# A change to a kernel

A Trainium2 kernel in raw Bass. Each change is traced through the code before it is run; then its result is given, and at the end why.

## The inputs

From the reference program:

~~~python
kernel_name = 'mk_conv_seq_d2_conv_nhwc128_r4_c4fa64'
~~~

The reference program's inputs, by name, type and shape:

~~~text
x: float32 [1, 64, 64, 32]
L0_conv_tm_ln_in_w: float32 [2, 32]
L0_conv_tm_ln_in_b: float32 [2, 32]
L0_conv_tm_ap_w: float32 [2, 32, 32]
L0_conv_tm_ap_b: float32 [2, 32]
L0_conv_tm_ag_w: float32 [2, 32, 32]
L0_conv_tm_ag_b: float32 [2, 32]
L0_conv_tm_bp_w: float32 [2, 32, 32]
L0_conv_tm_bp_b: float32 [2, 32]
L0_conv_tm_bg_w: float32 [2, 32, 32]
L0_conv_tm_bg_b: float32 [2, 32]
L0_conv_tm_g_w: float32 [2, 32, 32]
L0_conv_tm_g_b: float32 [2, 32]
L0_conv_tm_lnout_w: float32 [2, 32]
L0_conv_tm_lnout_b: float32 [2, 32]
L0_conv_tm_zo_w: float32 [2, 32, 32]
L0_conv_tm_zo_b: float32 [2, 32]
L0_conv_ta_ln_w: float32 [2, 32]
L0_conv_ta_ln_b: float32 [2, 32]
L0_conv_ta_q_w: float32 [2, 32, 128]
L0_conv_ta_k_w: float32 [2, 32, 128]
L0_conv_ta_v_w: float32 [2, 32, 128]
L0_conv_ta_b_w: float32 [2, 32, 4]
L0_conv_ta_g_w: float32 [2, 32, 128]
L0_conv_ta_g_b: float32 [2, 128]
L0_conv_ta_o_w: float32 [2, 128, 32]
L0_conv_ta_o_b: float32 [2, 32]
L0_conv_pt_ln_w: float32 [32]
L0_conv_pt_ln_b: float32 [32]
L0_conv_pt_1_w: float32 [32, 128]
L0_conv_pt_1_b: float32 [128]
L0_conv_pt_2_w: float32 [128, 32]
L0_conv_pt_2_b: float32 [32]
L1_conv_w1: float32 [32, 8]
L1_conv_b1: float32 [8]
L1_conv_gamma: float32 [8]
L1_conv_beta: float32 [8]
L1_conv_mean: float32 [8]
L1_conv_var: float32 [8]
L1_conv_w2: float32 [8, 200]
L1_conv_b2: float32 [200]
~~~

## The kernel

This version passes the check below. Parts that the changes do not touch are left out, as marked.

~~~python
from contextlib import ExitStack
import concourse.bass as bass
from concourse import mybir
ALU = mybir.AluOpType
ACT = mybir.ActivationFunctionType
F32 = mybir.dt.float32
F32R = mybir.dt.float32r
AX_X = mybir.AxisListType.X
N = 64
C = 32
GB = 128 // C
RB = N // GB
F = RB * N
HALF = F // 2
HB = RB // 2
H = 4
# ... lines 17 to 21 left out
PW = N + 2 * PAD
# ... lines 23 to 29 left out
for _n in ("pt_w", "pt_b", "pt_b2", "fold_tm0", "fold_tm1", "fold_pt", "bn_b1", "bn_gamma", "bn_beta", "bn_mean", "bn_var",
           "tm0_gb", "tm1_gb", "ta0_gb", "ta1_gb",
           "eps5", "eps5x16", "eps3", "mask_g0", "mask_g1", "lo_z", "lo_w", "lo_q", "lo_pair", "lo_row"):
# ... lines 33 to 35 left out
TAW = 2 * 128 + GB * H + C
CONST = ("center", "mean", "ident", "bdscale", "pair")
def build_program(nc, z_rows, z_cols, vecs, consts, selrow, tm_w, tm_rows, ta_w, ta_qk, pt_w, inv_w1, inv_w2, out):
    with ExitStack() as ctx:
        def sb(name, cols, dt=F32, parts=128):
# ... lines 41 to 47 stand in the diff
        def shared(name):
            for norm in NORMS:
                if name == norm + "_xn":
                    return "ln_xn", 2 * [n for n in NORMS if n not in LN_BIAS_FOLDED].index(norm)
                if name.startswith(norm + "_"):
                    return "ln_" + name[len(norm) + 1:], 2 * NORMS.index(norm)
            for kind in ("tm", "ta"):
                if name[:2] == kind and name[2] in "01" and name[3] == "_":
                    return kind + name[3:], int(name[2]) * RAISES.get(name[4:], 2)
            return name, 0
        def sig(name):
            name = shared(name)[0]
            if name not in signals:
                signals[name] = ctx.enter_context(nc.semaphore(name))
            return signals[name]
        def at(name, count):
            return shared(name)[1] + count
        psum = ctx.enter_context(nc.psum_tensor("psum", [128, 8 * HALF], F32))
        bank = [psum[:, i * HALF:(i + 1) * HALF] for i in range(8)]
        z0R = sb("z0R", F)
        z0T = sb("z0T", F)
# ... lines 69 to 72 left out
        taw = sb("taw", 2 * TAW)
        ptw = sb("ptw", 4 * 128 + C)
        ivw1 = sb("ivw1", 128)
        def V(name):
            return vec[:, VEC[name]:VEC[name] + 1]
# ... lines 78 to 83 left out
        pairr = sb("pairr", 128, F32R)
        wyh = sb("wyh", 2 * H * 128)
        wohalf = sb("wohalf", 2 * C)
        identr = sb("identr", 128, F32R)
# ... lines 88 to 91 left out
        ab = sb("ab", RB * 128)
        vals = sb("vals", 8 * HALF)
        gth = sb("gth", GB * F)
        og = sb("og", GB * F)
        braw = sb("braw", H * N)
        bhi = sb("bhi", H * N, F32R)
        bst = sb("bst", 2 * H * N, F32R)
        mx = sb("mx", 16 * 8, F32R)
        rsum = sb("rsum", 16 * 8)
        rinv = sb("rinv", 16 * 8)
        NE = 4
        soft = sb("soft", 8 * HALF)
        E_ = [soft[:, i * HALF:(i + 1) * HALF] for i in range(NE)]
        PN = [soft[:, i * HALF:(i + 1) * HALF] for i in (4, 5)]
        PT = [soft[:, i * HALF:(i + 1) * HALF] for i in (6, 7)]
        lnroom = sb("lnroom", 4 * F)
        sq, logv, rstd, xn = [[room[:, i * F:(i + 1) * F] for room in (lnroom, Y)] for i in range(4)]
        x = sb("x", F)
        y = sb("y", F)
        gate = sb("gate", F)
        gateR = sb("gateR", F)
        th = sb("th", F)
        xg = gateR
        abth = soft[:, 4 * HALF:5 * HALF]
# ... lines 116 to 122 stand in the diff
        z2R = sb("z2R", F)
        z2T, z4T, z3T = z0R, z0T, z1R
        perm = [vals[:, 0:F], vals[:, F:2 * F], gate]
        arrive = [vals[:, 2 * F:3 * F], vals[:, 3 * F:4 * F], z1T]
        qk = soft[0:32, 0:2 * 2 * H * 128]
        rowraw = gate[0:4, 0:4 * C]
# ... lines 129 to 131 left out
        hid = [og[:, i * HALF:(i + 1) * HALF] for i in range(8)]
        xpad = soft[:, 0:PH * PW]
        zr = x
        zhi = gateR[:, :].bitcast(F32R)
        zst = sb("zst", F, F32R)
        NPROD, NSUM = 8, 4
        prod = [gth[:, i * F:(i + 1) * F] for i in range(4)] + [vals[:, i * F:(i + 1) * F] for i in range(4)]
# ... lines 139 to 145 stand in the diff
            return ap.rearrange("p (n r g) -> p n g r", n=HB, g=GB)
        def sorted_cols(ap):
            return ap.rearrange("p (n g r) -> p n g r", n=HB, g=GB)
        xpad_v = xpad[:, :].rearrange("p (a b) -> p a b", b=PW)
        def window(ch, dr, dn):
            r0 = PAD + HB * ch + dr
            return xpad_v[:, r0:r0 + HB, PAD + dn:PAD + dn + N]
        def rows8(ap):
            return ap.rearrange("p (a b) -> p a b", b=N)
        AB_BANKS = ((4, 5, 6, 7), (0, 1, 2, 3))
        T_ORDER = (0, 2, 1, 3)
        def unit_parts(b):
            return bank[b].rearrange("p (r a k) -> p r a k", a=2, k=C)
        TILES = 16
        LAG_T, LAG_A, LAG_G, LAG_OUT = 3, 4, 5, 6
# ... lines 161 to 175 stand in the diff
            return buf.rearrange("p (n r) -> p n r", r=RB)[:, :, 4 * m:4 * m + 4]
        TAP_ORDER = sorted(range(TAPS), key=lambda p: (p % KS != PAD, p))
        HEAD_SINGLES, PAIRS = 1, 12
        SUMS = [(i,) for i in range(HEAD_SINGLES)]
# ... lines 180 to 183 left out
        def kern_banks(i):
            return psum[:, (2 + 2 * (i % 3)) * HALF:(4 + 2 * (i % 3)) * HALF]
# ... lines 186 to 201 left out
        def _(sp):
            for ch in range(2):
                sp.dma_start(half(z0R, ch), z_rows[:, ch * HALF:(ch + 1) * HALF]).then_inc(sig(f"in_z0R_{ch}"), 16)
            sp.dma_start(tmw[:, 0:768], tm_w[:, 0:768]).then_inc(sig("in_tmw"), 16)
            sp.dma_start(z0T[:, :], z_cols).then_inc(sig("in_z0T"), 16)
            sp.wait_ge(sig("in_tmw"), at("in_tmw", 16))
            sp.dma_start(cst[:, 256:], consts[:, 256:]).then_inc(sig("in_const"), 16)
            sp.dma_start(tmw[:, 768:], tm_w[:, 768:]).then_inc(sig("in_tmw1"), 16)
            sp.dma_start(ptw[:, :], pt_w).then_inc(sig("in_ptw"), 16)
            sp.wait_ge(sig("tm0_ab"), at("tm0_ab", 8))
            sp.dma_start(taw[:, :], ta_w).then_inc(sig("in_taw"), 16)
            sp.dma_start(ivw1[:, :], inv_w1).then_inc(sig("in_ivw1"), 16)
            sp.dma_start(qk[:, :], ta_qk).then_inc(sig("in_qk"), 16)
            sp.dma_start(ivw2raw, inv_w2).then_inc(sig("in_ivw2"), 16)
            def relayout(i, name):
                sp.wait_ge(sig(f"{name}_permuted"), at(f"{name}_permuted", 1))
                sp.dma_start(hop[i][:, :], perm[i][:, :]).then_inc(sig(f"{name}_hop"), 16)
                sp.wait_ge(sig(f"{name}_hop"), at(f"{name}_hop", 16))
                for g in range(GB):
                    sp.dma_start(arrive[i][g * C:(g + 1) * C, :].rearrange("c (s f) -> c s f", s=GB),
                                 hop[i][:, g * RB * RB:(g + 1) * RB * RB].rearrange("(s c) f -> c s f", s=GB),
                                 ).then_inc(sig(f"{name}_arrived"), 16)
# ... lines 224 to 238 stand in the diff
            for ch in range(2):
                sp.wait_ge(sig("inv_result"), at("inv_result", ch + 1))
                sp.dma_start(out[:, ch * HALF:(ch + 1) * HALF], half(res, ch)).then_inc(sig("stored"), 16)
            sp.wait_ge(sig("stored"), at("stored", 32))
        @block.gpsimd
        def _(pool):
            pool.memset(selraw[:, :], 0.0).then_inc(sig("sel_zero"), 1)
            pool.wait_ge(sig("sel_zero"), at("sel_zero", 1))
            for ch in range(2):
                pool.dma_start(selraw[2 * ch:2 * ch + 2, N * ch:N * ch + N], selrow[:, 0:N]).then_inc(sig("in_rows"), 16)
# ... lines 249 to 255 left out
            def settle(i, name, dst, is_gate=False):
# ... lines 257 to 259 left out
                if is_gate:
                    op = pool.tensor_scalar(dst, src, 0.5, 0.5, ALU.mult, ALU.add)
# ... lines 262 to 268 left out
            def attention(st):
                def opened(ch):
                    for g in range(GB):
                        pool.wait_ge(sig(f"{st}_g_act"), at(f"{st}_g_act", GB * ch + g + 1))
                        part = gth[:, g * F + ch * HALF:g * F + (ch + 1) * HALF]
                        pool.tensor_scalar(part, part, 1.0, 1.0, ALU.mult, ALU.add).then_inc(sig(f"{st}_opened"), 1)
                opened(0)
                for t in range(1, TILES + LAG_G):
                    if t <= TILES:
                        u = t - 1
                        pool.wait_ge(sig(f"{st}_rinv"), at(f"{st}_rinv", u + 1))
                        if u >= 2:
                            pool.wait_ge(sig(f"{st}_ptrans"), at(f"{st}_ptrans", u - 1))
                        pool.tensor_tensor(
                            PN[u % 2][:, :].rearrange("p (a k) -> p a k", k=N),
# ... lines 284 to 290 stand in the diff
                        m, g = tile_of(u)
                        pos = slice(g * F + 4 * m * N, g * F + 4 * (m + 1) * N)
                        if u < TILES - 1:
                            pool.wait_ge(sig(f"{st}_opened"), at(f"{st}_opened", GB * (m // 2) + g + 1))
                            pool.wait_ge(sig(f"{st}_avout"), at(f"{st}_avout", u + 1))
                            pool.tensor_tensor(og[:, pos], gth[:, pos], avout[u % 2], ALU.mult).then_inc(sig(f"{st}_og"), 1)
            permute(2, "z2", z2R, "tm1_z")
            settle(2, "z2", z2T)
            attention("ta0")
            attention("ta1")
            pool.wait_ge(sig("ta1_probs"), at("ta1_probs", TILES))
            pool.memset(xpad[:, :], 0.0).then_inc(sig("xpad_zero"), 1)
            for i in range(PAIRS):
# ... lines 304 to 307 left out
                pool.tensor_tensor(psums[i % NSUM], prod[SUMS[j][0] % NPROD], prod[SUMS[j][1] % NPROD], ALU.add).then_inc(sig("inv_sum"), 1)
        @block.scalar
        def _(act):
            def squares(name):
                src, dst, sset, cb, vb, w, eps = LN[name]
                for ch in range(2):
                    act.wait_ge(sig(f"{name}_centered"), at(f"{name}_centered", ch + 1))
                    nc.scalar.activation(half(sq[sset], ch), bank[cb[ch]][:, :], ACT.Square).then_inc(sig(f"{name}_sq"), 1)
            def log_variance(name, ch):
                src, dst, sset, cb, vb, w, eps = LN[name]
                act.wait_ge(sig(f"{name}_var"), at(f"{name}_var", ch + 1))
                nc.scalar.activation(half(logv[sset], ch), bank[vb[ch]][:, :], ACT.Ln, bias=V(eps)).then_inc(sig(f"{name}_logv"), 1)
            def inverse_deviation(name, ch):
                sset = LN[name][2]
                act.wait_ge(sig(f"{name}_logv"), at(f"{name}_logv", ch + 1))
                nc.scalar.activation(half(rstd[sset], ch), half(logv[sset], ch), ACT.Exp, scale=-0.5).then_inc(sig(f"{name}_rstd"), 1)
# ... lines 324 to 340 left out
            nc.scalar.activation(bnscale[:, 0:1], V("bn_var"), ACT.Ln, bias=V("eps3")).then_inc(sig("bn_log"), 1)
# ... lines 342 to 359 left out
            def t_out(st):
                for b in (0, 1):
# ... lines 362 to 365 left out
                    nc.scalar.activation(tP[:, :].rearrange("m (n g c) -> m c g n", g=GB, c=C)[:, 8 * b:8 * b + 8],
                                         bank[b][0:64, :].rearrange("m (c g n) -> m c g n", c=8, g=GB),
                                         ACT.Copy).then_inc(sig(f"{st}_tP_act"), 1)
            def t_back(st):
                act.wait_ge(sig(f"{st}_ttr"), at(f"{st}_ttr", 1))
                nc.scalar.activation(sorted_cols(half(tB, 0)), raw_cols(bank[6][:, :]), ACT.Copy).then_inc(sig(f"{st}_tB_act"), 1)
# ... lines 372 to 385 left out
            nc.scalar.preload_act_table_set("natural_log_exp_and_others")
            t_out("tm1")
            t_back("tm1")
# ... lines 389 to 404 stand in the diff
                                             ACT.Copy).then_inc(sig(f"{st}_v_act"), 1)
                def gate(ch, g):
                    act.wait_ge(sig(f"{st}_gates"), at(f"{st}_gates", GB * ch + g + 1))
                    nc.scalar.activation(gth[:, g * F + ch * HALF:g * F + (ch + 1) * HALF], bank[GBANKS[ch][g]], ACT.Tanh,
                                         bias=halfgb[:, 2 + s:3 + s], scale=0.5).then_inc(sig(f"{st}_g_act"), 1)
                def exponentials(t):
                    act.wait_ge(sig(f"{st}_lowered"), at(f"{st}_lowered", t + 1))
                    if t >= NE:
                        act.wait_ge(sig(f"{st}_probs"), at(f"{st}_probs", t - NE + 1))
                    nc.scalar.activation(E_[t % NE], bank[t % 4], ACT.Exp).then_inc(sig(f"{st}_exp"), 1)
                def transposed_out(u):
# ... lines 416 to 418 left out
                    nc.scalar.activation(PT[u % 2], bank[T_BANK], ACT.Copy).then_inc(sig(f"{st}_PT"), 1)
                def values_out(u):
                    act.wait_ge(sig(f"{st}_av"), at(f"{st}_av", u + 1))
                    if u >= 2:
# ... lines 423 to 437 stand in the diff
            attention("ta1", 1)
            layer_norm("pt_ln", False)
            act.wait_ge(sig("folded"), 1)
# ... lines 441 to 444 left out
            for ch in range(2):
                act.wait_ge(sig("inv_zproj"), at("inv_zproj", ch + 1))
                nc.scalar.activation(half(zr, ch), bank[2 + ch][:, :], ACT.Relu, bias=bnscale[:, 3:4],
                                     scale=bnscale[:, 2:3]).then_inc(sig("inv_zr"), 1)
            for ch in range(2):
                act.wait_ge(sig("inv_acc"), len(SUMS))
                nc.scalar.activation(half(res, ch), bank[ch][:, :], ACT.Copy).then_inc(sig("inv_result"), 1)
        @block.vector
        def _(dve):
            def layer_norm(name):
                src, dst, sset, cb, vb, w, eps = LN[name]
                if name in LN_BIAS_FOLDED:
                    for ch in range(2):
                        dve.wait_ge(sig(f"{name}_rstd"), at(f"{name}_rstd", ch + 1))
                        nc.vector.scalar_tensor_tensor(half(dst, ch), bank[cb[ch]], V(w + "_w"), half(rstd[sset], ch),
                                                       ALU.mult, ALU.mult).then_inc(sig(f"{name}_x"), 1)
                    return
                for ch in range(2):
                    dve.wait_ge(sig(f"{name}_rstd"), at(f"{name}_rstd", ch + 1))
                    nc.vector.tensor_tensor(half(xn[sset], ch), bank[cb[ch]][:, :], half(rstd[sset], ch),
                                            ALU.mult).then_inc(sig(f"{name}_xn"), 1)
                    dve.wait_ge(sig(f"{name}_xn"), at(f"{name}_xn", ch + 1))
                    nc.vector.tensor_scalar(half(dst, ch), half(xn[sset], ch), V(w + "_w"), V(w + "_b"),
                                            ALU.mult, ALU.add).then_inc(sig(f"{name}_x"), 1)
            nc.vector.memset(sq[0][:, 0:256], 0.0).then_inc(sig("blank"), 1)
            dve.wait_ge(sig("in_vec"), at("in_vec", 16))
            nc.vector.tensor_scalar(halfgb[:, :], vec[:, VEC["tm0_gb"]:VEC["tm0_gb"] + 4], 0.5, None, ALU.mult).then_inc(sig("halfgb"), 1)
# ... lines 472 to 475 left out
            nc.vector.scalar_tensor_tensor(rows[:, :], rowhi.bitcast(F32), V("lo_row")[0:4, :], rowraw[:, :],
                                           ALU.mult, ALU.add).then_inc(sig("rows_ready"), 1)
            layer_norm("tm0_ln")
            def score_weights():
                for s in range(2):
                    dve.wait_ge(sig("qk_product"), at("qk_product", s + 1))
                    nc.vector.tensor_tensor(wyh[:, s * 512:(s + 1) * 512].rearrange("p (h m) -> p h m", h=H),
                                            bank[6 + s][:, :].rearrange("p (h m) -> p h m", h=H),
                                            K("bdscale").unsqueeze(1).broadcast_to([128, H, 128]), ALU.mult).then_inc(sig("wyh_ready"), 1)
            def attention_constants():
                dve.wait_ge(sig("in_const"), at("in_const", 16))
                nc.vector.tensor_copy(pairr[:, :], K("pair")).then_inc(sig("pair_ready"), 1)
                nc.vector.tensor_copy(identr[:, :], K("ident")).then_inc(sig("pair_ready"), 1)
# ... lines 489 to 492 left out
            def other_weights():
                dve.wait_ge(sig("w2_hi"), at("w2_hi", 1))
                nc.vector.scalar_tensor_tensor(w2s[:, :], w2hi.bitcast(F32), V("lo_w"), ivw2raw,
                                               ALU.mult, ALU.add).then_inc(sig("w2_ready"), 1)
            def attention_weights():
# ... lines 498 to 503 left out
                nc.vector.tensor_tensor(bnscale[:, 0:1], V("bn_b1"), V("bn_mean"), ALU.subtract).then_inc(sig("bn_b"), 1)
                dve.wait_ge(sig("bn_b"), at("bn_b", 2))
                nc.vector.scalar_tensor_tensor(bnscale[:, 3:4], bnscale[:, 0:1], bnscale[:, 2:3], V("bn_beta"),
                                               ALU.mult, ALU.add).then_inc(sig("bn_ready"), 1)
            def ab_product(st):
                for hb in range(2):
                    for g in range(GB):
                        u = GB * hb + g
                        dve.wait_ge(sig(f"{st}_abtanh"), at(f"{st}_abtanh", u + 1))
                        nc.vector.scalar_tensor_tensor(
                            ab[:, :].rearrange("p (r g k) -> p r g k", g=GB, k=C)[:, HB * hb:HB * hb + HB, g, :],
                            abth[:, (u % 2) * 256:(u % 2) * 256 + 256].rearrange("p (r k) -> p r k", k=C), 1.0,
                            unit_parts(AB_BANKS[hb][g])[:, :, 0, :], ALU.add, ALU.mult).then_inc(sig(f"{st}_ab"), 1)
            def tm_rest(st, s, g, zres, znew, others, weights):
# ... lines 518 to 521 left out
                if st == "tm0":
                    dve.wait_ge(sig("bias_products"), 1)
                    nc.vector.tensor_tensor(folded[:, :], bank[7][:, 0:3], vec[:, VEC["fold_tm0"]:VEC["fold_tm0"] + 3],
                                            ALU.add).then_inc(sig("folded"), 1)
                dve.wait_ge(sig(f"{st}_ttr"), at(f"{st}_ttr", 2))
                nc.vector.tensor_copy(sorted_cols(half(tB, 1)), raw_cols(bank[7][:, :])).then_inc(sig(f"{st}_tB_dve"), 1)
# ... lines 528 to 531 left out
                if st == "tm0":
                    for ch in range(2):
                        dve.wait_ge(sig("tm0_gtanh"), at("tm0_gtanh", ch + 1))
                        nc.vector.tensor_scalar(half(gate, ch), half(th, ch), 0.5, 0.5, ALU.mult, ALU.add).then_inc(sig("tm0_gate"), 1)
# ... lines 536 to 541 left out
                for ch in range(2):
                    dve.wait_ge(sig(f"{st}_zo"), at(f"{st}_zo", ch + 1))
                    nc.vector.scalar_tensor_tensor(half(upd, ch), bank[6 + ch][:, :], folded[:, s:s + 1], half(g, ch),
                                                   ALU.add, ALU.mult).then_inc(sig(f"{st}_upd"), 1)
                for ch in range(2):
                    dve.wait_ge(sig(f"{st}_upd"), at(f"{st}_upd", ch + 1))
                    nc.vector.tensor_tensor(half(znew, ch), half(upd, ch), half(zres, ch), ALU.add).then_inc(sig(f"{st}_z"), 1)
            ab_product("tm0")
            tm_rest("tm0", 0, gate, z0T, z1T, (), involution_weights)
# ... lines 551 to 553 left out
            def attention(st, s, zres, znew, others, part_of):
# ... lines 555 to 557 left out
                def residual(m):
                    for name in others if m == 0 else ():
                        dve.wait_ge(sig(name), at(name, 1))
                    dve.wait_ge(sig(f"{st}_oproj"), at(f"{st}_oproj", m + 1))
                    src = bank[OUT_BANK][:, 0:256]
                    if part_of is cols_of:
# ... lines 564 to 581 stand in the diff
                                              bank[VBANKS[ch][g]]).then_inc(sig(f"{st}_v_dve"), 1)
                def maximum(t):
# ... lines 584 to 600 stand in the diff
                        pos = slice(g * F + 4 * m * N, g * F + 4 * (m + 1) * N)
                        dve.wait_ge(sig(f"{st}_opened"), at(f"{st}_opened", 8))
                        dve.wait_ge(sig(f"{st}_av"), at(f"{st}_av", TILES))
                        nc.vector.tensor_tensor(
                            og[:, pos].rearrange("p (i a q) -> p a i q", i=2, a=2),
                            gth[:, pos].rearrange("p (i a q) -> p a i q", i=2, a=2), av_pairs(), ALU.mult).then_inc(sig(f"{st}_og"), 1)
                    if t >= LAG_OUT and (t - LAG_OUT) % GB == GB - 1:
                        residual((t - LAG_OUT) // GB)
            attention_weights()
            attention("ta0", 0, z2T, z3T, ("z2_settled",), cols_of)
            attention("ta1", 1, z3T, z4T, (), rows_of)
            layer_norm("pt_ln")
            def relu(n):
                dve.wait_ge(sig("pt_hproj"), at("pt_hproj", n + 1))
                nc.vector.tensor_scalar(hid[n], bank[4 + n % 4], folded[:, 2:3], 0.0, ALU.add, ALU.max).then_inc(sig("pt_hdve"), 1)
            def padded_result(ch):
                dve.wait_ge(sig("xpad_zero"), at("xpad_zero", 1))
                dve.wait_ge(sig("pt_hused"), at("pt_hused", ch + 1))
                nc.vector.scalar_tensor_tensor(window(ch, 0, 0), rows8(bank[ch][:, :]), V("pt_b2"), rows8(half(z4T, ch)),
                                               ALU.add, ALU.add).then_inc(sig("pt_z"), 1)
# ... lines 621 to 626 left out
            for ch in range(2):
                dve.wait_ge(sig("inv_zr"), at("inv_zr", ch + 1))
                nc.vector.tensor_copy(half(zhi, ch), half(zr, ch)).then_inc(sig("inv_zhi"), 1)
                dve.wait_ge(sig("inv_zhi"), at("inv_zhi", ch + 1))
                nc.vector.scalar_tensor_tensor(half(zst, ch), half(zhi, ch).bitcast(F32), V("lo_z"), half(zr, ch),
                                               ALU.mult, ALU.add).then_inc(sig("inv_zst"), 1)
            for i, p in enumerate(TAP_ORDER):
# ... lines 634 to 644 left out
                nc.vector.scalar_tensor_tensor(rows8(prod[i % NPROD]), rows8(kern_banks(i)),
                                               vec[:, VEC["b2"] + p:VEC["b2"] + p + 1],
                                               xpad_v[:, p % KS:p % KS + RB, p // KS:p // KS + N],
                                               ALU.add, ALU.mult).then_inc(sig("inv_prod"), 1)
        @block.tensor
        def _(pe):
            mm = nc.tensor.matmul
# ... lines 652 to 654 left out
            def centre(name, waits):
                src, dst, sset, cb, vb, w, eps = LN[name]
                for ch in range(2):
                    for who, count in waits[ch]:
                        pe.wait_ge(sig(who), at(who, count))
                    mm(bank[cb[ch]], K("center"), half(src, ch), start=name not in LN_OF_SUM, stop=True,
                       skip_group_check=True).then_inc(sig(f"{name}_centered"), 1)
# ... lines 662 to 679 left out
            def query_key_products():
                pe.wait_ge(sig("in_qk"), at("in_qk", 16))
                for s in range(2):
                    for h in range(H):
                        q0 = s * 1024 + h * 128
                        last = mm(bank[6 + s][:, h * 128:(h + 1) * 128], qk[:, q0:q0 + 128], qk[:, q0 + 512:q0 + 640], start=True, stop=True)
# ... lines 686 to 695 left out
            def ab_projections(st, s, hb):
# ... lines 697 to 699 left out
                for r in range(HB):
                    for ch in range(2):
                        for g in range(GB):
                            r0 = (HB * hb + r) * N
                            w0 = s * 768 + g * 128
                            w = tmw[C * g:C * g + C, w0:w0 + 128].rearrange("p (a h k) -> p a h k", h=2, k=C)[:, :, ch, :]
                            last = mm(bank[AB_BANKS[hb][g]][N * ch:N * ch + N, 2 * C * r:2 * C * r + 2 * C].rearrange("p (a k) -> p a k", k=C),
# ... lines 707 to 713 left out
            def triangle(st, lhs_kind, between):
                pe.wait_ge(sig(f"{st}_ab"), at(f"{st}_ab", 8))
                for c in [hf * CH + cc for cc in range(CH) for hf in range(2)]:
# ... lines 717 to 721 left out
                    last = mm(bank[c // 8][0:64, (c % 8) * N:(c % 8 + 1) * N].rearrange("p (g r) -> p g r", g=GB),
                              kept[:, :, lhs_kind * CH + cc], moved[:, :, :, (1 - lhs_kind) * CH + cc], start=True, stop=True)
                    if c % 8 == 7:
                        last.then_inc(sig(f"{st}_t"), 1)
            def triangle_back(st, s, in_gap):
                if st == "tm0":
# ... lines 728 to 731 left out
                    for tm in range(2):
                        mm(bank[7][:, tm:tm + 1], tmw[:, tm * 768 + 640:tm * 768 + 768], V(f"tm{tm}_lnout_b"), start=True, stop=True,
                           skip_group_check=True)
                    mm(bank[7][:, 2:3], ptw[0:C, 0:128], V("pt_b")[0:C, :], start=True, stop=True,
                       skip_group_check=True).then_inc(sig("bias_products"), 1)
# ... lines 737 to 741 left out
                for n in range(RB):
                    if n == HB:
                        pe.wait_ge(sig("folded"), 1)
                    last = nc.tensor.transpose(bank[6 + n // HB][:, (n % HB) * N:(n % HB + 1) * N],
                                               tP[:, n * 128:(n + 1) * 128], K("ident")[0:64, 0:64])
                    if n % HB == HB - 1:
                        last.then_inc(sig(f"{st}_ttr"), 1)
                layer_norm(f"{st}_lno", ([(f"{st}_tB_act", 1)], [(f"{st}_tB_dve", 1)]), 1)
                in_gap()
                for ch in range(2):
                    pe.wait_ge(sig(f"{st}_lno_x"), at(f"{st}_lno_x", ch + 1))
                    mm(bank[6 + ch][:, :], tmw[:, s * 768 + 640:s * 768 + 768], half(y, ch), start=True, stop=True).then_inc(sig(f"{st}_zo"), 1)
# ... lines 754 to 778 left out
            triangle_back("tm1", 1, in_gap)
            def attention(st, s, swap, ln_waits):
                w0 = s * TAW
                layer_norm(f"{st}_ln", ln_waits, 0 if s == 0 else None)
                if s == 0:
                    query_key_products()
# ... lines 785 to 801 stand in the diff
                            last = mm(bank[VBANKS[ch][g]][:, 128 * j:128 * j + 128], x[C * g:C * g + C, r * N:(r + 2) * N], taw[C * g:C * g + C, w0:w0 + 128],
                                      start=True, stop=True, skip_group_check=True)
                            if j == 3:
                                last.then_inc(sig(f"{st}_vproj"), 1)
                def gates(ch):
                    for g in range(GB):
                        mm(bank[GBANKS[ch][g]], taw[C * g:C * g + C, w0 + 128:w0 + 256], x[C * g:C * g + C, ch * HALF:(ch + 1) * HALF],
# ... lines 809 to 815 stand in the diff
                                m, g = tile_of(t)
                                r = 4 * m + 2 * i2 + a
                                last = mm(bank[t % 4][64 * i2:64 * i2 + 64, :].rearrange("p (h a k) -> p h a k", h=H, a=2)[:, :, a, :],
                                          x[C * g:C * g + C, r * N:(r + 1) * N],
                                          Y[C * g:C * g + C, :].rearrange("p (h f) -> p h f", h=H)[:, :, r * N:(r + 1) * N],
# ... lines 821 to 841 stand in the diff
                    pe.wait_ge(sig(f"{st}_og"), at(f"{st}_og", 4 * m + 4))
                    if m == 0:
                        pe.wait_ge(sig(f"{st}_g_act"), at(f"{st}_g_act", 6))
                    else:
                        pe.wait_ge(sig(f"{st}_znew"), at(f"{st}_znew", m))
                    for b in range(GB):
                        if swap:
                            q = og[:, :].rearrange("p (g r q) -> p q g r", g=GB, r=RB)[:, b * RB:(b + 1) * RB, :, 4 * m:4 * m + 4]
                        else:
                            q = rows_of(og[:, b * F:(b + 1) * F], m)
# ... lines 852 to 859 stand in the diff
                        else:
                            pe.wait_ge(sig(f"{st}_PT"), at(f"{st}_PT", u))
                        pe.wait_ge(sig(f"{st}_probs"), at(f"{st}_probs", u + 1))
                        for h in range(H):
# ... lines 864 to 874 stand in the diff
                        pe.wait_ge(sig(f"{st}_PT"), at(f"{st}_PT", u + 1))
                        if u == 0:
                            pe.wait_ge(sig(f"{st}_g_act"), at(f"{st}_g_act", 8))
                        else:
                            pe.wait_ge(sig(f"{st}_avout"), at(f"{st}_avout", u))
                        for i2 in range(2):
                            v0 = value_block(m, g, i2)
                            for a in range(2):
                                for h in range(H):
                                    last = mm(bank[AV_BANK + a][C * h:C * h + C, 64 * i2:64 * i2 + 64],
                                              vals[64 * a:64 * a + 64, v0 + C * h:v0 + C * h + C],
# ... lines 886 to 892 stand in the diff
                        out_projection((t - LAG_OUT) // GB)
            attention("ta0", 0, True, ([("tm1_upd", 1)], [("tm1_upd", 2)]))
            attention("ta1", 1, False, ([("ta0_znew", 4)], []))
            layer_norm("pt_ln", ([("ta1_znew", 2)], [("ta1_znew", 4)]))
            pe.wait_ge(sig("in_ptw"), at("in_ptw", 16))
            def hidden(ns):
                for n in ns:
# ... lines 900 to 902 left out
                    mm(bank[4 + n % 4], ptw[:, (n % 4) * 128:(n % 4 + 1) * 128], half(x, n // 4), start=True, stop=True,
                       ).then_inc(sig("pt_hproj"), 1)
            def second_layer(ch):
                pe.wait_ge(sig("pt_hact"), 2 * ch + 2)
                pe.wait_ge(sig("pt_hdve"), 2 * ch + 2)
                for g in range(GB):
                    last = mm(bank[ch][C * g:C * g + C, :], ptw[:, 512:512 + C], hid[4 * ch + g], start=True, stop=True,
                              skip_group_check=True)
                last.then_inc(sig("pt_hused"), 1)
# ... lines 912 to 915 left out
            for ch in range(2):
# ... lines 917 to 919 left out
                mm(rows8(bank[2 + ch][:, :]), ivw1[:, :], window(ch, 0, 0), start=True, stop=True).then_inc(sig("inv_zproj"), 1)
# ... lines 921 to 923 left out
            LAG = 2
            kern = 0
            for j in range(len(SUMS) + LAG):
                while kern < TAPS and (j >= len(SUMS) or kern <= SUMS[j][-1]):
# ... lines 928 to 930 left out
                    for ch in range(2):
                        pe.wait_ge(sig("inv_zst"), ch + 1)
                        last = mm(half(kern_banks(kern), ch), w2s[:, p * 128:(p + 1) * 128], half(zst, ch), start=True, stop=True)
                    last.then_inc(sig("inv_kern"), 1)
# ... lines 935 to 944 left out
                for ch in range(2):
                    last = mm(bank[ch], K("ident"), half(term, ch), start=(j == LAG), stop=(j == len(SUMS) + LAG - 1))
                last.then_inc(sig("inv_acc"), 1)
# ... lines 948 to 1028 left out
        args.append(nc.dram_tensor(name, v.shape, F32, kind="ExternalInput").ap())
# ... lines 1030 to 1033 left out
~~~

## The check

Each version is built for the chip and then run in the instruction-level simulator with its race detector on. The run must end, and the outputs must be finite and agree with the reference within bounds. A version can fail by a data race, a semaphore race, a deadlock, NaN or inf, wrong values, a read of memory that it has not written, or a refusal by the build. The simulator fills memory that was never written with NaN and refuses most reads of bytes that still belong to an earlier tile.

## Change 1, to the kernel above

~~~diff
--- before.py
+++ after.py
@@ -41,7 +41,7 @@
             return ctx.enter_context(nc.sbuf_tensor(name, [parts, cols], dt))
         signals = {}
         NORMS = ("tm0_ln", "tm0_lng", "tm0_lno", "tm1_ln", "tm1_lno", "ta0_ln", "ta1_ln", "pt_ln")
-        RAISES = {"abproj": 8, "abtanh": 8, "ab": 8, "t": 4, "tB_act": 1, "tB_dve": 1, "bhi": 1, "braw": 32, "bias_hop": 16,
+        RAISES = {"abproj": 8, "abtanh": 8, "ab": 8, "t": 4, "tB_act": 1, "tB_dve": 1, "bhi": 1, "bst": 1,
                   "yproj": 8, "y_act": 4, "y_dve": 4, "vproj": 8, "v_act": 4, "v_dve": 4, "gates": 8, "g_act": 8, "opened": 8, "znew": 4, "oproj": 4}
         RAISES.update({k: 16 for k in ("scores", "max", "lowered", "exp", "sum", "rinv", "probs", "ptrans", "PT", "av", "og")})
         RAISES["avout"] = 15
@@ -116,7 +116,6 @@
         tP = og[0:64, 0:2 * F]
         tB = og[:, 2 * F:3 * F]
         upd = og[:, 3 * F:4 * F]
-        brow = y[0:16, :]
         avout = [y[:, i * 256:(i + 1) * 256] for i in range(2)]
         z1T = sb("z1T", F)
         z1R = sb("z1R", F)
@@ -139,7 +138,6 @@
         psums = [lnroom[:, i * F:(i + 1) * F] for i in range(NSUM)]
         res = Y[:, 0:F]
         hop = [nc.dram_tensor(f"hop{i}", (128, F), F32, kind="Internal").ap() for i in range(3)]
-        bias_hop = [nc.dram_tensor(f"bias_hop{i}", (GB * H, F), F32, kind="Internal").ap() for i in range(2)]
         def half(buf, ch):
             return buf[:, ch * HALF:(ch + 1) * HALF]
         def raw_cols(ap):
@@ -161,15 +159,21 @@
         QUADS = 4
         def tile_of(t):
             return t // GB, t % GB
-        YBANKS = ((2, 3, 6, 7), (0, 1, 4, 5))
-        VBANKS = ((2, 3, 6, 7), (0, 1, 4, 5))
-        GBANKS = ((2, 3, 6, 7), (4, 5, 6, 7))
+        YBANKS = ((0, 1, 6, 7), (4, 5, 6, 7))
+        VBANKS = ((2, 3, 4, 5), (4, 5, 6, 7))
+        GBANKS = ((4, 5, 6, 7), (4, 5, 6, 7))
+        BIAS_BANK = 2
         T_BANK, OUT_BANK, AV_BANK = 4, 5, 6
         def value_block(m, g, i2):
             return ((m // 2) * GB + g) * HALF + ((m % 2) * 2 + i2) * 128
         def av_pairs():
             return psum[:, AV_BANK * HALF:(AV_BANK + 2) * HALF].rearrange("p (a f) -> p a f", a=2)[:, :, 0:128].rearrange(
                 "p a (i q) -> p a i q", i=2)
+        def bias_part(par):
+            return psum[64 * par:64 * par + 64, BIAS_BANK * HALF:(BIAS_BANK + GB) * HALF].rearrange("k (g f) -> k g f", g=GB)[
+                :, :, 0:HB * H].rearrange("k g (j h) -> k g j h", h=H)
+        def bias_rows(dup, par):
+            return braw[64 * dup:64 * dup + 64, :].rearrange("k (h g j a) -> k a g j h", h=H, g=GB, a=2)[:, par]
         def rows_of(buf, m):
             return buf[:, 4 * m * N:4 * (m + 1) * N]
         def cols_of(buf, m):
@@ -224,15 +228,6 @@
             relayout(0, "z1")
             relayout(1, "gate1")
             relayout(2, "z2")
-            def attention(st, s):
-                sp.wait_ge(sig(f"{st}_brow"), at(f"{st}_brow", 2))
-                sp.dma_start(bias_hop[s][:, :], brow).then_inc(sig(f"{st}_bias_hop"), 16)
-                sp.wait_ge(sig(f"{st}_bias_hop"), at(f"{st}_bias_hop", 16))
-                for part in range(2):
-                    sp.dma_start(braw[part * N:(part + 1) * N, :].rearrange("q (h k) -> q h k", h=H),
-                                 bias_hop[s].rearrange("(h g) (r k) -> (g r) h k", h=H, k=N)).then_inc(sig(f"{st}_braw"), 16)
-            attention("ta0", 0)
-            attention("ta1", 1)
             sp.wait_ge(sig("pt_z"), at("pt_z", 2))
             sp.dma_start(xpad_v[C:128, 0:PAD, :], xpad_v[0:128 - C, RB:RB + PAD, :]).then_inc(sig("halo"), 16)
             sp.dma_start(xpad_v[0:128 - C, PAD + RB:PH, :], xpad_v[C:128, PAD:2 * PAD, :]).then_inc(sig("halo"), 16)
@@ -284,7 +279,7 @@
                             E_[u % NE][:, :].rearrange("p (a k) -> p a k", k=N),
                             rinv[:, 8 * u:8 * u + 8].unsqueeze(2).broadcast_to([128, 8, N]), ALU.mult,
                         ).then_inc(sig(f"{st}_probs"), 1)
-                    if t == 4:
+                    if t == 3:
                         opened(1)
                     if t >= LAG_G:
                         u = t - LAG_G
@@ -389,16 +384,15 @@
             layer_norm("tm1_lno", False, loaded=True)
             def attention(st, s):
                 layer_norm(f"{st}_ln", loaded=s == 0)
-                for ch in range(2):
-                    act.wait_ge(sig(f"{st}_bproj"), at(f"{st}_bproj", ch + 1))
-                    nc.scalar.activation(brow[:, ch * HALF:(ch + 1) * HALF], bank[4 + ch][0:16, :],
-                                         ACT.Copy).then_inc(sig(f"{st}_brow"), 1)
-                for ch in range(2):
+                act.wait_ge(sig(f"{st}_bproj"), at(f"{st}_bproj", 2))
+                for par in range(2):
+                    nc.scalar.activation(bias_rows(par, par), bias_part(par), ACT.Copy).then_inc(sig(f"{st}_b_act"), 1)
+                def factors_out(ch):
                     for h in (0, 2):
                         act.wait_ge(sig(f"{st}_yproj"), at(f"{st}_yproj", 4 * ch + h + 1))
                         nc.scalar.activation(half(Y[:, h * F:(h + 1) * F], ch), bank[YBANKS[ch][h]],
                                              ACT.Copy).then_inc(sig(f"{st}_y_act"), 1)
-                for ch in range(2):
+                def values_from(ch):
                     for g in (0, 2):
                         act.wait_ge(sig(f"{st}_vproj"), at(f"{st}_vproj", 4 * ch + g + 1))
                         nc.scalar.activation(vals[:, (4 * ch + g) * HALF:(4 * ch + g + 1) * HALF], bank[VBANKS[ch][g]],
@@ -423,15 +417,23 @@
                         act.wait_ge(sig(f"{st}_og"), at(f"{st}_og", u - 1))
                     nc.scalar.activation(
                         avout[u % 2][:, :].rearrange("p (i a q) -> p a i q", i=2, a=2), av_pairs(), ACT.Copy).then_inc(sig(f"{st}_avout"), 1)
+                factors_out(0)
+                values_from(0)
                 for g in range(GB):
                     gate(0, g)
-                for t in range(TILES + LAG_A):
-                    if LAG_T <= t < TILES + LAG_T:
+                exponentials(0)
+                exponentials(1)
+                factors_out(1)
+                exponentials(2)
+                exponentials(3)
+                values_from(1)
+                for g in range(GB):
+                    gate(1, g)
+                for t in range(LAG_T, TILES + LAG_A):
+                    if t < TILES + LAG_T:
                         transposed_out(t - LAG_T)
-                    if t < TILES:
+                    if GB <= t < TILES:
                         exponentials(t)
-                    if t < GB:
-                        gate(1, t)
                     if LAG_A <= t < TILES + LAG_A - 1:
                         values_out(t - LAG_A)
             attention("ta0", 0)
@@ -564,18 +566,23 @@
                         src = src.rearrange("p (n r) -> p n r", r=4)
                     nc.vector.scalar_tensor_tensor(part_of(znew, m), src, V(f"{st}_ob"), part_of(zres, m),
                                                    ALU.add, ALU.add).then_inc(sig(f"{st}_znew"), 1)
-                for ch in range(2):
+                dve.wait_ge(sig(f"{st}_bproj"), at(f"{st}_bproj", 2))
+                for par in range(2):
+                    nc.vector.tensor_copy(bias_rows(1 - par, par), bias_part(par)).then_inc(sig(f"{st}_b_dve"), 1)
+                dve.wait_ge(sig(f"{st}_b_act"), at(f"{st}_b_act", 2))
+                dve.wait_ge(sig(f"{st}_b_dve"), at(f"{st}_b_dve", 2))
+                nc.vector.tensor_copy(bhi[:, :], braw[:, :]).then_inc(sig(f"{st}_bhi"), 1)
+                dve.wait_ge(sig(f"{st}_bhi"), at(f"{st}_bhi", 1))
+                nc.vector.scalar_tensor_tensor(bst[:, :].rearrange("p (h a q) -> p h a q", h=H, a=2),
+                                               bhi[:, :].bitcast(F32).rearrange("p (h q) -> p h q", h=H).unsqueeze(2).broadcast_to([128, H, 2, N]),
+                                               V("lo_pair"),
+                                               braw[:, :].rearrange("p (h q) -> p h q", h=H).unsqueeze(2).broadcast_to([128, H, 2, N]),
+                                               ALU.mult, ALU.add).then_inc(sig(f"{st}_bst"), 1)
+                def factors_out(ch):
                     for h in (1, 3):
                         dve.wait_ge(sig(f"{st}_yproj"), at(f"{st}_yproj", 4 * ch + h + 1))
                         nc.vector.tensor_copy(half(Y[:, h * F:(h + 1) * F], ch), bank[YBANKS[ch][h]]).then_inc(sig(f"{st}_y_dve"), 1)
-                dve.wait_ge(sig(f"{st}_braw"), at(f"{st}_braw", 32))
-                nc.vector.tensor_copy(bhi[:, :], braw[:, :]).then_inc(sig(f"{st}_bhi"), 1)
-                dve.wait_ge(sig(f"{st}_bhi"), at(f"{st}_bhi", 1))
-                for again in range(2):
-                    nc.vector.scalar_tensor_tensor(bst[:, :].rearrange("p (h a k) -> p h a k", h=H, a=2)[:, :, again, :],
-                                                   bhi[:, :].bitcast(F32).rearrange("p (h k) -> p h k", h=H), V("lo_pair"),
-                                                   braw[:, :].rearrange("p (h k) -> p h k", h=H), ALU.mult, ALU.add).then_inc(sig(f"{st}_bst"), 1)
-                for ch in range(2):
+                def values_from(ch):
                     for g in (1, 3):
                         dve.wait_ge(sig(f"{st}_vproj"), at(f"{st}_vproj", 4 * ch + g + 1))
                         nc.vector.tensor_copy(vals[:, (4 * ch + g) * HALF:(4 * ch + g + 1) * HALF],
@@ -584,17 +591,28 @@
                     dve.wait_ge(sig(f"{st}_scores"), at(f"{st}_scores", t + 1))
                     nc.vector.tensor_reduce(mx[:, 8 * t:8 * t + 8], bank[t % 4].rearrange("p (a k) -> p a k", k=N), AX_X, ALU.max,
                                             negate=True).then_inc(sig(f"{st}_max"), 1)
-                maximum(0)
-                for t in range(TILES + LAG_OUT):
-                    if t + 1 < TILES:
+                def total(u):
+                    dve.wait_ge(sig(f"{st}_exp"), at(f"{st}_exp", u + 1))
+                    nc.vector.tensor_reduce(rsum[:, 8 * u:8 * u + 8], E_[u % NE].rearrange("p (a k) -> p a k", k=N),
+                                            AX_X, ALU.add).then_inc(sig(f"{st}_sum"), 1)
+                    dve.wait_ge(sig(f"{st}_sum"), at(f"{st}_sum", u + 1))
+                    nc.vector.reciprocal(rinv[:, 8 * u:8 * u + 8], rsum[:, 8 * u:8 * u + 8]).then_inc(sig(f"{st}_rinv"), 1)
+                factors_out(0)
+                values_from(0)
+                for t in range(4):
+                    maximum(t)
+                total(0)
+                factors_out(1)
+                total(1)
+                maximum(4)
+                maximum(5)
+                total(2)
+                values_from(1)
+                for t in range(LAG_T, TILES + LAG_OUT):
+                    if 6 <= t + 1 < TILES:
                         maximum(t + 1)
-                    if 1 <= t <= TILES:
-                        u = t - 1
-                        dve.wait_ge(sig(f"{st}_exp"), at(f"{st}_exp", u + 1))
-                        nc.vector.tensor_reduce(rsum[:, 8 * u:8 * u + 8], E_[u % NE].rearrange("p (a k) -> p a k", k=N),
-                                                AX_X, ALU.add).then_inc(sig(f"{st}_sum"), 1)
-                        dve.wait_ge(sig(f"{st}_sum"), at(f"{st}_sum", u + 1))
-                        nc.vector.reciprocal(rinv[:, 8 * u:8 * u + 8], rsum[:, 8 * u:8 * u + 8]).then_inc(sig(f"{st}_rinv"), 1)
+                    if 4 <= t <= TILES:
+                        total(t - 1)
                     if t == TILES + LAG_A - 1:
                         u = TILES - 1
                         m, g = tile_of(u)
@@ -785,17 +803,17 @@
                 pe.wait_ge(sig("in_taw"), at("in_taw", 16))
                 for ch in range(2):
                     pe.wait_ge(sig(f"{st}_ln_x"), at(f"{st}_ln_x", ch + 1))
-                    mm(bank[4 + ch][0:16, :], taw[:, w0 + 256:w0 + 272], half(x, ch), start=True, stop=True).then_inc(sig(f"{st}_bproj"), 1)
-                for ch in range(2):
+                    for j in range(4 * ch, 4 * ch + 4):
+                        for g in range(GB):
+                            last = mm(bank[BIAS_BANK + g][:, H * j:H * j + H], x[C * g:C * g + C, 2 * j * N:(2 * j + 2) * N],
+                                      taw[C * g:C * g + C, w0 + 256 + g:w0 + 272 + g - GB + 1:GB], start=True, stop=True, skip_group_check=True)
+                    last.then_inc(sig(f"{st}_bproj"), 1)
+                def factors(ch):
                     for h in range(H):
-                        if ch == 1 and YBANKS[ch][h] >= 4:
-                            pe.wait_ge(sig(f"{st}_brow"), at(f"{st}_brow", YBANKS[ch][h] - 3))
-                        pe.wait_ge(sig("wyh_ready"), at("wyh_ready", 2 if s == 1 or h == 3 else 1))
+                        pe.wait_ge(sig("wyh_ready"), at("wyh_ready", 2))
                         mm(bank[YBANKS[ch][h]], wyh[:, s * 512 + h * 128:s * 512 + (h + 1) * 128], half(x, ch),
                            start=True, stop=True).then_inc(sig(f"{st}_yproj"), 1)
                 def values(ch):
-                    pe.wait_ge(sig(f"{st}_y_act"), at(f"{st}_y_act", 2 * ch + 2))
-                    pe.wait_ge(sig(f"{st}_y_dve"), at(f"{st}_y_dve", 2 * ch + 2))
                     for j in range(4):
                         for g in range(GB):
                             r = 8 * ch + 2 * j
@@ -809,7 +827,9 @@
                            start=True, stop=True, skip_group_check=True).then_inc(sig(f"{st}_gates"), 1)
                 def scores(p):
                     for t in (2 * p, 2 * p + 1):
-                        mm(bank[t % 4], pairr[:, :], bst[:, :], start=True, stop=False, skip_group_check=True)
+                        for h in range(H):
+                            mm(bank[t % 4][:, 128 * h:128 * h + 128], bst[:, 128 * h:128 * h + 128], pairr[:, :], start=h == 0, stop=False,
+                               skip_group_check=True)
                     for a in range(2):
                         for i2 in range(2):
                             for t in (2 * p, 2 * p + 1):
@@ -821,21 +841,39 @@
                                           start=False, stop=False, skip_group_check=True)
                                 if a == 1 and i2 == 1:
                                     last.then_inc(sig(f"{st}_scores"), 1)
+                def lower(t):
+                    pe.wait_ge(sig(f"{st}_max"), at(f"{st}_max", t + 1))
+                    mm(bank[t % 4].rearrange("p (a k) -> p a k", k=N), identr[:, :],
+                       mx[:, 8 * t:8 * t + 8].unsqueeze(2).broadcast_to([128, 8, N]),
+                       start=False, stop=True, skip_group_check=True).then_inc(sig(f"{st}_lowered"), 1)
+                factors(0)
+                pe.wait_ge(sig(f"{st}_b_act"), at(f"{st}_b_act", 2))
+                pe.wait_ge(sig(f"{st}_b_dve"), at(f"{st}_b_dve", 2))
                 values(0)
-                values(1)
+                pe.wait_ge(sig(f"{st}_bst"), at(f"{st}_bst", 1))
+                pe.wait_ge(sig("pair_ready"), at("pair_ready", 2))
+                pe.wait_ge(sig(f"{st}_y_act"), at(f"{st}_y_act", 2))
+                pe.wait_ge(sig(f"{st}_y_dve"), at(f"{st}_y_dve", 2))
+                scores(0)
                 pe.wait_ge(sig(f"{st}_v_act"), at(f"{st}_v_act", 2))
                 pe.wait_ge(sig(f"{st}_v_dve"), at(f"{st}_v_dve", 2))
                 gates(0)
-                pe.wait_ge(sig(f"{st}_bst"), at(f"{st}_bst", 2))
-                pe.wait_ge(sig("pair_ready"), at("pair_ready", 2))
-                pe.wait_ge(sig(f"{st}_v_act"), at(f"{st}_v_act", 3))
-                pe.wait_ge(sig(f"{st}_v_dve"), at(f"{st}_v_dve", 3))
-                scores(0)
-                pe.wait_ge(sig(f"{st}_g_act"), at(f"{st}_g_act", 2))
                 scores(1)
+                lower(0)
+                lower(1)
+                pe.wait_ge(sig(f"{st}_g_act"), at(f"{st}_g_act", 4))
+                factors(1)
+                lower(2)
+                lower(3)
+                pe.wait_ge(sig(f"{st}_exp"), at(f"{st}_exp", 2))
+                scores(2)
+                pe.wait_ge(sig(f"{st}_y_act"), at(f"{st}_y_act", 4))
+                pe.wait_ge(sig(f"{st}_y_dve"), at(f"{st}_y_dve", 4))
+                values(1)
+                pe.wait_ge(sig(f"{st}_exp"), at(f"{st}_exp", 4))
+                scores(3)
                 pe.wait_ge(sig(f"{st}_v_act"), at(f"{st}_v_act", 4))
                 pe.wait_ge(sig(f"{st}_v_dve"), at(f"{st}_v_dve", 4))
-                pe.wait_ge(sig(f"{st}_g_act"), at(f"{st}_g_act", 4))
                 gates(1)
                 def out_projection(m):
                     pe.wait_ge(sig("wo_ready"), at("wo_ready", 2))
@@ -852,8 +890,8 @@
                         last = mm(bank[OUT_BANK][C * b:C * b + C, 0:256], wohalf[:, s * C:(s + 1) * C], q,
                                   start=True, stop=True, skip_group_check=True)
                     last.then_inc(sig(f"{st}_oproj"), 1)
-                for t in range(TILES + LAG_OUT):
-                    if LAG_T <= t < TILES + LAG_T:
+                for t in range(LAG_T, TILES + LAG_OUT):
+                    if t < TILES + LAG_T:
                         u = t - LAG_T
                         if u == 0:
                             pe.wait_ge(sig(f"{st}_g_act"), at(f"{st}_g_act", 5))
@@ -864,11 +902,8 @@
                             last = nc.tensor.transpose(bank[T_BANK][:, 128 * h:128 * h + 128],
                                                        PN[u % 2][:, 128 * h:128 * h + 128], K("ident"))
                         last.then_inc(sig(f"{st}_ptrans"), 1)
-                    if t < TILES:
-                        pe.wait_ge(sig(f"{st}_max"), at(f"{st}_max", t + 1))
-                        mm(bank[t % 4].rearrange("p (a k) -> p a k", k=N), identr[:, :],
-                           mx[:, 8 * t:8 * t + 8].unsqueeze(2).broadcast_to([128, 8, N]),
-                           start=False, stop=True, skip_group_check=True).then_inc(sig(f"{st}_lowered"), 1)
+                    if GB <= t < TILES:
+                        lower(t)
                     if LAG_A <= t < TILES + LAG_A:
                         u = t - LAG_A
                         m, g = tile_of(u)
@@ -886,7 +921,7 @@
                                               PT[u % 2][64 * a:64 * a + 64, 128 * h + 64 * i2:128 * h + 64 * i2 + 64],
                                               start=True, stop=True, skip_group_check=True)
                         last.then_inc(sig(f"{st}_av"), 1)
-                    if t >= 2 and t % 2 == 0 and t + 3 < TILES:
+                    if t >= 6 and t % 2 == 0 and t + 3 < TILES:
                         pe.wait_ge(sig(f"{st}_exp"), at(f"{st}_exp", t))
                         scores(t // 2 + 1)
                     if t >= LAG_OUT and (t - LAG_OUT) % GB == GB - 1:
~~~

### Trace

1. Hunks in order.
- `RAISES`: `braw`, `bias_hop` go; `bst` becomes 1. `b_act`, `b_dve`, `bproj` take the default 2.
- `brow` (alias of `y`) and `bias_hop` (DRAM) go.
- `YBANKS`, `VBANKS`, `GBANKS` change; `BIAS_BANK`, `bias_part`, `bias_rows` are new.
- sync: the bias round trip goes.
- gpsimd: `opened(1)` moves from t=4 to t=3.
- scalar: two bias copies into `braw`; factors, values, gates and exponentials are interleaved.
- vector: two bias copies, `bhi`, one `bst` write, `total`; reordered.
- tensor: 32 bias matmuls into banks 2..5, four bias matmuls per score tile, `lower`, a new order and a shorter loop.

2. Counts. `bproj` rises once per ch, so 2. `b_act` and `b_dve` rise once per par, so 2 each. `bst` rises once. `y_act`, `y_dve`, `v_act`, `v_dve` still reach 4, and `g_act` 8. `at` offsets for ta1 agree with these. No printed wait remains on `brow`, `bias_hop` or `braw` as signals. The sync queue goes from `relayout(2, "z2")` to `pt_z`, which needs nothing from the removed block.

3. Bias values. N=64, C=32, GB=4, RB=16, HB=8, H=4. The rhs slice `w0+256+g : w0+272+g-GB+1 : GB` has length 13 at step 4, so four columns h*4+g; for g=3 it stops at w0+272. The old unpack `"(h g) (r k) -> (g r) h k"` used the same numbering. The stationary operand is [32,128], so output partition 64*par+k holds r=2j+par, in bank 2+g, columns 4j..4j+3. At j=0 columns 0..3, at j=7 columns 28..31. `bias_part` takes columns 0:32 of banks 2..5 as [64,4,8,4]; `bias_rows` is [64,4,8,4] with column h*64+g*16+2j+a. So `braw` is now [k, h, q], the transpose of the old one. Four row tiles g write four different banks, which is what the Trainium skill's PSUM page requires of row tiles.

4. Is the transposition undone? The old matmul used `pairr` as stationary and `bst` as moving; the new one swaps them. `bst` column 128h+64a+q becomes output partition 64a+q, and the columns come from `pairr`. This gives bias_h[q,k] at column 128h+64a+k if `pair` is symmetric in its two halves. Its contents are left out, but it summed the same two halves before, with output index m modulo 64. Flags: h=0 has start and clears the bank's bits; h=1..3 find clear bits in disjoint columns and overwrite; later matmuls accumulate. That holds up.

5. Bank handover on the tensor queue. `factors(0)` uses 0,1,6,7 after `wyh_ready` 2, which frees 6,7. `values(0)` uses 2..5 after `b_act` 2 and `b_dve` 2. `scores(0)` uses 0,1 after `y_act` 2, `y_dve` 2. `gates(0)` uses 4..7 after `v_act` 2, `v_dve` 2. `scores(1)` uses 2,3, freed by the same waits. `factors(1)` uses 4..7 after `g_act` 4. `scores(2)` uses 0,1 after `exp` 2. `values(1)` uses 4..7 after `y_act` 4, `y_dve` 4. `scores(3)` uses 2,3 after `exp` 4. `gates(1)` follows `v_act` 4, `v_dve` 4. Each write follows its evacuation.

6. Deadlock? Scalar: exp0 needs lowered 1, which needs max 1, issued ahead of `factors(1)`. Vector: max 0..3 need only scores(0) and scores(1). total(0) needs exp 1, max4 needs scores(2), which needs exp 2; total(2) needs exp 3, after `factors_out(1)`. `values_from(1)` follows on both engines, so gates(1) proceed. gpsimd at t=3: probs(2) needs ptrans 1, which needs `g_act` 5 and probs 1; `opened(1)` needs `g_act` 8. Neither g_act waits on probs, since exp 0..3 do not. Middle trip t=6: `lower(6)` needs max(6), done at vector t=5; scores(4) need exp 6. exp4 needs probs 1. Last: t=12 issues scores(7), t=15 lowers 15. No cycle.

7. Y halves: scores 0..3 cover t=0..7, m=0..1, rows 0..7, all ch 0. scores(4) at t=6 follows `y_act` 4. Safe. `braw` writes: scalar has partitions 0..63 even columns and 64..127 odd; vector has the complement, so the bytes are disjoint and all 256 columns of 128 partitions are written before `bhi` reads.

8. Are the operands legal? `bst` uses three free dims in each pattern, and the skill's vector page lists three 3-D patterns for the two-tensor form. The vector copy reads partitions 64.. and writes 0.. (and the reverse); nothing shown forbids different start quadrants. All reads of PSUM are by scalar or vector.

9. Bias banks against the norm: the bias matmuls for ch 0 write all of 2..5 after `ln_x` 1 only, while ch 1 of the norm may still be in progress. The banks in `LN` and the scalar order of that norm are left out, so this stays open.

10. Who reads the bias banks, and when? Scalar: `act.wait_ge(sig(f"{st}_bproj"), at(f"{st}_bproj", 2))`, then `bias_part(0)`, `bias_part(1)`. Vector: `dve.wait_ge(sig(f"{st}_bproj"), at(f"{st}_bproj", 2))`, then `bias_part(0)`, `bias_part(1)`. Both are released by the same count, and both start at psum partitions 0..63 of banks 2..5. No wait lies between them: `b_act` is waited on by vector only after its two copies, and scalar never waits for `b_dve`. So two engines read the same bank and the same quadrants with nothing ordering them, in ta0 and again in ta1.

11. Does reading alone matter? The skill's PSUM page says that any two of the three engines on one bank and quadrant at once raise a collision, reads against reads included, and that colliding readers mostly get wrong data. The printed sharing elsewhere is ordered: `ab_product` waits `abtanh` before reading the bank scalar read, and Y and values are split by bank between the engines. The new pair has no such split. Whether this simulator counts two reads is not shown.

12. Weighing. Values, counts, handover and cycles hold up. The unordered scalar and vector reads of banks 2..5 are present on every schedule, at the start of ta0, and are met first. The unseen norm banks are a second, weaker doubt of the same kind. The forecast is a PSUM bank conflict, with real uncertainty about whether a read-read pair is reported.

Verdict before the run: it fails with a data race (chance of passing: 46 in 100).

### Result

The version was refused by the build.

~~~text
AssertionError: scalar_tensor_tensor: in0 lowers to [[256, 128], [64, 4], [0, 2], [1, 64]], which has 3 free dimensions of more than one element; the compiler back end takes at most two besides the partition dimension (contiguous dimensions merge: slice or rearrange the operand so that they do, or issue one scalar_tensor_tensor per outer index) (the compiler back end: "ScalarTensorTensor instruction requires 2D or 3D inputs")
  line 1066, in kernel: build_program(nc, *args)
  line 454, in build_program: @block.vector
  line 628, in _: attention("ta0", 0, z2T, z3T, ("z2_settled",), cols_of)
  line 576, in attention: nc.vector.scalar_tensor_tensor(bst[:, :].rearrange("p (h a q) -> p h a q", h=H, a=2),
~~~

## Trying a fix

The build refuses the single `scalar_tensor_tensor` that writes `bst`. Its in0 is `bhi` broadcast over `a`: [256, 128] is the partition dimension, then [64, 4] for `h`, [0, 2] for `a` and [1, 64] for `q`. The step of 0 stands between `h` and `q`, so nothing merges and three free dimensions remain, where the message allows two. The `braw` operand has the same shape. Change 1 set this off by replacing the loop over `again` with `.unsqueeze(2).broadcast_to([128, H, 2, N])`; step 8 wrongly accepted the three dimensions. A repair is one instruction per copy, with `h` and `q` as its only free dimensions. Both are counted here, so `bst` rises by 2 per attention, the default of `RAISES`, and the tensor queue waits for 2. The other printed `scalar_tensor_tensor` calls have at most two free dimensions.

~~~diff
--- before.py
+++ after.py
@@ -42,5 +42,5 @@
         signals = {}
         NORMS = ("tm0_ln", "tm0_lng", "tm0_lno", "tm1_ln", "tm1_lno", "ta0_ln", "ta1_ln", "pt_ln")
-        RAISES = {"abproj": 8, "abtanh": 8, "ab": 8, "t": 4, "tB_act": 1, "tB_dve": 1, "bhi": 1, "bst": 1,
+        RAISES = {"abproj": 8, "abtanh": 8, "ab": 8, "t": 4, "tB_act": 1, "tB_dve": 1, "bhi": 1,
                   "yproj": 8, "y_act": 4, "y_dve": 4, "vproj": 8, "v_act": 4, "v_dve": 4, "gates": 8, "g_act": 8, "opened": 8, "znew": 4, "oproj": 4}
         RAISES.update({k: 16 for k in ("scores", "max", "lowered", "exp", "sum", "rinv", "probs", "ptrans", "PT", "av", "og")})
@@ -574,9 +574,8 @@
                 nc.vector.tensor_copy(bhi[:, :], braw[:, :]).then_inc(sig(f"{st}_bhi"), 1)
                 dve.wait_ge(sig(f"{st}_bhi"), at(f"{st}_bhi", 1))
-                nc.vector.scalar_tensor_tensor(bst[:, :].rearrange("p (h a q) -> p h a q", h=H, a=2),
-                                               bhi[:, :].bitcast(F32).rearrange("p (h q) -> p h q", h=H).unsqueeze(2).broadcast_to([128, H, 2, N]),
-                                               V("lo_pair"),
-                                               braw[:, :].rearrange("p (h q) -> p h q", h=H).unsqueeze(2).broadcast_to([128, H, 2, N]),
-                                               ALU.mult, ALU.add).then_inc(sig(f"{st}_bst"), 1)
+                for again in range(2):
+                    nc.vector.scalar_tensor_tensor(bst[:, :].rearrange("p (h a q) -> p h a q", h=H, a=2)[:, :, again, :],
+                                                   bhi[:, :].bitcast(F32).rearrange("p (h q) -> p h q", h=H), V("lo_pair"),
+                                                   braw[:, :].rearrange("p (h q) -> p h q", h=H), ALU.mult, ALU.add).then_inc(sig(f"{st}_bst"), 1)
                 def factors_out(ch):
                     for h in (1, 3):
@@ -851,5 +850,5 @@
                 pe.wait_ge(sig(f"{st}_b_dve"), at(f"{st}_b_dve", 2))
                 values(0)
-                pe.wait_ge(sig(f"{st}_bst"), at(f"{st}_bst", 1))
+                pe.wait_ge(sig(f"{st}_bst"), at(f"{st}_bst", 2))
                 pe.wait_ge(sig("pair_ready"), at("pair_ready", 2))
                 pe.wait_ge(sig(f"{st}_y_act"), at(f"{st}_y_act", 2))
~~~

Each instruction now has only `h` and `q` as free dimensions, the form the passing version used, so the refusal should go. The count of 2 agrees in both attentions: `at` gives 2 for ta0 and 4 for ta1. The tensor block was not yet built when the message came. The norm's banks under the early bias matmuls, and the shared reads of banks 2 to 5, remain the main doubts, but passing is more likely. Chance of passing: 70 in 100.

The patched version failed with a data race.

~~~text
PsumBankConflict: PSUM bank conflict (core 0): PE WRITE(psum) and the earlier Activation READ(psum) both use PSUM bank 3, partitions 0-31, and nothing orders them: the earlier instruction is Activation instruction #65 and engine PE is only synchronized with Activation instructions through #64. Two engines may not access one 2048-byte PSUM bank within the same 32-partition quadrant at the same time, reads included and whether or not their bytes overlap (here partitions 0-127 on Activation and 0-127 on PE): the bank is one single-ported RAM per partition and the hardware does not arbitrate. On trn2 the NEFF runs to completion and NRT reports TRAINIUM_NC_ERROR_TYPE_PSUM_COLLISION (NRT_EXEC_COMPLETED_WITH_ERR, code 1004), a colliding read can return corrupted data and a colliding Activation or DVE write is mostly dropped; measured for every pairing of a PE write, an Activation read or write and a DVE read or write in one block, clean across quadrants and across banks. Order the two with a semaphore wait, or put them on different banks. (neuron-cc's scheduler fences such pairs, in a pass 
~~~

### A second try, on top of the first

The first fault is gone; another that it hid shows. Activation #65 reads all of partitions 0-127, so it is no `bias_part` copy of 64 partitions. PE is ordered only through #64, likely the `inverse_deviation` behind `ln_x` 1; #65 is then likely `log_variance` of ch 1 of a norm that keeps bank 3, a choice left out. Step 9 left this open: change 1 lets the first bias matmuls write banks 2 to 5 after `ln_x` 1. Waiting for 2 puts every norm read first. The message, cut at "in a pass", counts reads against reads too, so steps 10 and 11 name the same slip: both engines start at `bias_part(0)`. Vector should start at par 1, and each engine's second copy should wait for the other's first. That keeps each copy's operands as they are.

~~~diff
--- before.py
+++ after.py
@@ -387,4 +387,6 @@
                 act.wait_ge(sig(f"{st}_bproj"), at(f"{st}_bproj", 2))
                 for par in range(2):
+                    if par == 1:
+                        act.wait_ge(sig(f"{st}_b_dve"), at(f"{st}_b_dve", 1))
                     nc.scalar.activation(bias_rows(par, par), bias_part(par), ACT.Copy).then_inc(sig(f"{st}_b_act"), 1)
                 def factors_out(ch):
@@ -568,5 +570,7 @@
                                                    ALU.add, ALU.add).then_inc(sig(f"{st}_znew"), 1)
                 dve.wait_ge(sig(f"{st}_bproj"), at(f"{st}_bproj", 2))
-                for par in range(2):
+                for par in (1, 0):
+                    if par == 0:
+                        dve.wait_ge(sig(f"{st}_b_act"), at(f"{st}_b_act", 1))
                     nc.vector.tensor_copy(bias_rows(1 - par, par), bias_part(par)).then_inc(sig(f"{st}_b_dve"), 1)
                 dve.wait_ge(sig(f"{st}_b_act"), at(f"{st}_b_act", 2))
@@ -802,5 +806,5 @@
                 pe.wait_ge(sig("in_taw"), at("in_taw", 16))
                 for ch in range(2):
-                    pe.wait_ge(sig(f"{st}_ln_x"), at(f"{st}_ln_x", ch + 1))
+                    pe.wait_ge(sig(f"{st}_ln_x"), at(f"{st}_ln_x", 2))
                     for j in range(4 * ch, 4 * ch + 4):
                         for g in range(GB):
~~~

`ln_x` 2 follows both halves of the norm, so its reads of banks 2 to 5 end before any bias write. The first copies use partitions 0-63 and 64-127, different quadrants; the second ones each wait for a first one, so no cycle arises and both counts still reach 2. The later handovers of step 5 appear ordered. The left-out banks and the value bounds remain as risks, smaller than the chance of a pass. Chance of passing: 77 in 100.

The patched version passed the check.

The run confirms that the patched version passes; it was not run on a chip. The patch cures the fault for the check, and the bank conflict of the second message is gone. That the norm keeps bank 3 was a guess at left-out lines, and no run tested the reordered copies apart from the later wait. Given up are ch 0's bias matmuls during the norm's second half and each second copy's freedom to run beside the other engine's first.

## Why change 1 failed

The rule is the message's "2D or 3D inputs", which counts the partition dimension. Before the change `for again in range(2):` kept each instruction within it. The second rule is the second message's: two engines on one PSUM bank and quadrant need an order, reads included. Earlier each bias product wrote one bank, `bank[4 + ch]`, after its own half of the norm, and scalar's `brow` copy was its only printed reader.

On a chip. The build refuses this version, so no program exists and nothing reaches a chip.

The trace in hindsight. Step 8 asked the right question and closed it wrongly: "`bst` uses three free dims in each pattern, and the skill's vector page lists three 3-D patterns for the two-tensor form." It took 3-D to leave room for three free dimensions. The count was wrong too: the output merges to one, and only the inputs keep three. The removed lines made the same values with two instructions.

Step 12 ranked the shared bias reads first and the norm's banks as the weaker doubt. The build refused before either, and once that was mended the bank conflict reported was a tensor write against a scalar read, the kind that step 9 left open. Step 5 lists the writes from `factors(0)` on, and for those its "Each write follows its evacuation" holds; the earlier bias writes are not among them. The shared reads of step 10 stood in that version as well; no run reported them, and the patched version orders them.

To carry over. When a change folds repeated `scalar_tensor_tensor` calls into one through `unsqueeze` and `broadcast_to`, write each operand as step and count pairs, merge what is contiguous, and check that at most two free dimensions remain. A step of 0 in the middle prevents merging. When a write spreads to more PSUM banks, check its old wait against every read or write of the new ones by another engine. Two engines' reads of one bank and quadrant need an order as well.
